# A change to a kernel

A Trainium2 kernel in raw Bass. Each change is traced through the code before it is run; then its result is given, and at the end why.

## The inputs

From the reference program:

~~~python
kernel_name = 'mk_gnn_resnorm_d2_gnn_r8_f32ec6'
~~~

The reference program's inputs, by name, type and shape:

~~~text
x: float32 [6250, 256]
src: int32 [106250]
dst: int32 [106250]
edge_weight1: float32 [106250, 1]
L0_gnn_mW1: float32 [513, 256]
L0_gnn_mb1: float32 [256]
L0_gnn_ln_g: float32 [256]
L0_gnn_ln_b: float32 [256]
L0_gnn_mW2: float32 [256, 256]
L0_gnn_mb2: float32 [256]
L0_gnn_uW1: float32 [512, 256]
L0_gnn_ub1: float32 [256]
L0_gnn_uW2: float32 [256, 256]
L0_gnn_ub2: float32 [256]
L1_gnn_W: float32 [256, 256]
L1_gnn_b: float32 [256]
~~~

## The kernel

This version passes the check below. Parts that the changes do not touch are left out, as marked.

~~~python
import concourse.bass as bass
from concourse import mybir
from contextlib import ExitStack
N = 6250
D = 256
E = 106250
P = 128
H = D // P
LN_EPS = 1e-5
QT = 4
TILES = -(-E // P)
CHUNKS = -(-TILES // P)
FULL = E // P
REST = E - FULL * P
NB = 125
BLOCKS = N // NB
QUADS = -(-(TILES + BLOCKS - 1) // QT)
VISITS = QUADS * QT
ROWS = N + NB
PAD = N
SUMROWS = 50 * P
TABLES = QT
PARTS = 3
CW = D + 1
ROUND = 1.5 * 2.0 ** 23
MAGIC = 0x5F3759DF
XSLOTS = 4
NEWTON = 3
NEWTON_OPS = 3 + 3 * NEWTON
TILE_QUADS = -(-TILES // QT)
RING = 64
# ... lines 32 to 36 left out
def gnn(nc, x, src, dst, edge_w, mW1, mb1, ln_g, ln_b, mW2, mb2, uW1, ub1, uW2, ub2, W, b, out):
# ... lines 38 to 41 left out
    p_tab = nc.dram_tensor("p_tab", (ROWS, D), f32, kind="Internal").ap()
    rec_tab = nc.dram_tensor("rec_tab", (CHUNKS * P * P, 3), f32, kind="Internal").ap()
    x1_tab = nc.dram_tensor("x1_tab", (ROWS, D), f32, kind="Internal").ap()
    loc_tab = nc.dram_tensor("loc_tab", (1, VISITS * P), bf16, kind="Internal").ap()
    wgt_tab = nc.dram_tensor("wgt_tab", (PARTS, VISITS * P), bf16, kind="Internal").ap()
    sums = [nc.dram_tensor(f"sum_{r}", (SUMROWS, D), f32, kind="Internal").ap() for r in range(TABLES)]
    with ExitStack() as ctx:
        def sb(name, shape, dt=f32):
            return ctx.enter_context(nc.sbuf_tensor(name, shape, dt))
        def sem(name):
            return ctx.enter_context(nc.semaphore(name))
        ident = sb("ident", [P, P])
# ... lines 54 to 59 left out
        b2r = sb("b2r", [P, D], bf16)
# ... lines 61 to 64 left out
        arena = sb("arena", [P, BIG_W + RING0_W + WORK_W])
# ... lines 66 to 74 left out
        vloc = sb("vloc", [P, VISITS])
        vtab = sb("vtab", [P, VISITS], i32)
        vblk, vslot, tslot = (vtab[32 * i:32 * i + 1, :] for i in range(3))
        esrc = sb("esrc", [P, CHUNKS * P], i32)
        ekey = sb("ekey", [P, CHUNKS * P])
        ekeyh = sb("ekeyh", [P, 2, CHUNKS * P], bf16)
# ... lines 81 to 90 left out
        def cut(shape, dt=f32, parts=P):
            n = 1
            for m in shape:
                n *= m
            words = n if dt != bf16 else n // 2
            ap = arena[:, at_[0]:at_[0] + words]
            at_[0] += words
            assert at_[0] <= at_[1], at_
            ap = ap if dt == f32 else ap.bitcast(dt)
            names = "abcd"[:len(shape)]
            ap = ap.rearrange(f"p ({' '.join(names)}) -> p {' '.join(names)}", **dict(zip(names, shape)))
            return ap[0:parts]
# ... lines 103 to 105 left out
        msg = cut([2, QT, D])
        tot = cut([2, QT, D])
# ... lines 108 to 113 left out
        pick = cut([2, 2, VISITS])
        vdst = cut([VISITS])
        wrest = cut([2, VISITS])
        viota = cut([VISITS])
        viota_i = cut([VISITS]).bitcast(i32)
        VCH = -(-VISITS // P)
        locv = cut([VCH, P], bf16)
        wleft = cut([VCH, P])
        wvis = cut([PARTS, VCH, P], bf16)
# ... lines 123 to 125 left out
        pxin = cut([XSLOTS, D], parts=NB)
        prow = cut([2, D], parts=NB)
        qres = cut([2, D], parts=NB)
        w1cf = cut([2, D])
# ... lines 130 to 136 stand in the diff
        blk = cut([2, TABLES, D])
        half = cut([2, 2, D])
        agg = cut([2, D])
        col = cut([2, 2 * H, P])
# ... lines 141 to 146 left out
        assert LATE + 3328 <= BIG_W + RING0_W
        u1 = cut([2 * H, D])
        u2 = cut([H, D])
        ub1b = cut([D])
        ub2b = cut([D])
        wl = cut([H, D])
# ... lines 153 to 158 stand in the diff
        dif = sb("dif", [P, 2, QT, 2])
        sidx = sb("sidx", [P, 2, QT], i32)
        bst = sb("bst", [P, 2, QT, 6])
        mom = sb("mom", [P, 2, 5, QT])
        nwt = sb("nwt", [P, 2, 4, QT])
        tnum_i = sb("tnum_i", [P, CHUNKS], i32)
# ... lines 165 to 181 left out
        ps = ctx.enter_context(nc.psum_tensor("ps", [P, 8, 512], f32))
        PM, PZ, PP, PK = 0, 2, 4, 6
        def flat(ap):
            return ap.rearrange("p a b -> p (a b)")
# ... lines 186 to 191 left out
        s_const, s_constc, s_zeroed, s_pad = sem("s_const"), sem("s_constc"), sem("s_zeroed"), sem("s_pad")
        s_edges, s_weights, s_tables = sem("s_edges"), sem("s_weights"), sem("s_tables")
        s_ends, s_tile, s_prev, s_range = sem("s_ends"), sem("s_tile"), sem("s_prev"), sem("s_range")
        s_done_g, s_count, s_blk, s_pick, s_picked, s_visit = (sem("s_done_g"), sem("s_count"), sem("s_blk"),
                                                               sem("s_pick"), sem("s_picked"), sem("s_visit"))
        s_bias, s_wpart, s_wrow, s_wtr, s_wt = sem("s_bias"), sem("s_wpart"), sem("s_wrow"), sem("s_wtr"), sem("s_wt")
        s_xload = [sem(f"s_xload{i}") for i in range(XSLOTS)]
        s_xt, s_xtev, s_pqmm, s_prow, s_q1, s_qr, s_q2, s_q3 = (
            sem("s_xt"), sem("s_xtev"), sem("s_pqmm"), sem("s_prow"), sem("s_q1"), sem("s_qr"), sem("s_q2"), sem("s_q3"))
        s_pst = [sem("s_pst0"), sem("s_pst1")]
        s_turn_pool, s_turn_dve, s_turn_act = sem("s_turn_pool"), sem("s_turn_dve"), sem("s_turn_act")
        s_down, s_flag, f_ends, f_tile, f_prev, f_range = (sem("s_down"), sem("s_flag"), sem("f_ends"), sem("f_tile"),
                                                           sem("f_prev"), sem("f_range"))
# ... lines 205 to 216 stand in the diff
                 "omm", "oadd", "res", "stat", "mom", "newt", "norm"]
        k = [{n: sem(f"b{l}_{n}") for n in BLOCK} for l in range(2)]
# ... lines 219 to 226 stand in the diff
            with eng.Fori(lo // by, hi // by) as it:
                for k_ in range(by):
                    step(it * by + k_, k_ % slots)
# ... lines 230 to 235 stand in the diff
                step(q, q % 4)
            with eng.Fori(1, hi // 4) as it:
                for k_ in range(4):
                    step(it * 4 + k_, k_)
            for q in range(hi, TILE_QUADS + 2):
                step(q, q % 4)
# ... lines 242 to 247 left out
        def inverse_root(dve, v, w, sem_, at, beside=lambda i: None):
            nc.vector.tensor_scalar(w[2].bitcast(i32), v.bitcast(i32), 1, None, ALU.logical_shift_right)\
                .then_inc(sem_, 1)
            nc.vector.tensor_scalar(w[1], v, -0.5, None, ALU.mult).then_inc(sem_, 1)
            beside(0)
            dve.wait_ge(sem_, at + 1)
            nc.vector.tensor_scalar(w[3].bitcast(i32), w[2].bitcast(i32), -1.0, float(MAGIC), ALU.mult, ALU.add)\
                .then_inc(sem_, 1)
            beside(1)
            for i in range(NEWTON):
                dve.wait_ge(sem_, at + 3 + 3 * i)
                nc.vector.tensor_tensor(w[2], w[3], w[3], ALU.mult).then_inc(sem_, 1)
                beside(2 + 3 * i)
                dve.wait_ge(sem_, at + 4 + 3 * i)
                nc.vector.tensor_tensor(w[0], w[2], w[1], ALU.mult).then_inc(sem_, 1)
                beside(3 + 3 * i)
                dve.wait_ge(sem_, at + 5 + 3 * i)
# ... lines 265 to 270 stand in the diff
        def tiles_down(eng):
            eng.wait_ge(s_flag, 1)
            return eng.value_load(down_i[0:1, 0:1], min_val=0, max_val=TILES)
        @block.sync
        def _(sp):
            sp.wait_ge(s_pad, 3)
            last, left = CHUNKS - 1, FULL - (CHUNKS - 1) * P
# ... lines 278 to 285 left out
            for dest, arr in ((w1, mW1[0:2 * D, :]), (w2, mW2)):
                sp.dma_start(dest[:, :, :], arr.rearrange("(k p) d -> p k d", p=P)).then_inc(s_weights, 16)
            for dest, row in ((w1cf[:, 0, :], mW1[2 * D:2 * D + 1, :]), (b1b[:, :], mb1), (b2f[:, 0, :], mb2)):
                row = row if len(row.shape) == 2 else row.rearrange("(a n) -> a n", a=1)
                sp.dma_start(dest, row.to_broadcast([P, D])).then_inc(s_weights, 16)
            for a, row in enumerate((ln_g, ln_b)):
# ... lines 292 to 303 stand in the diff
                             rec_tab.rearrange("(k r e) a -> r k (e a)", r=P, e=P)).then_inc(f_load, 16)
            def pq_step(q, k):
                n = q + XSLOTS - 1
                if live(n, BLOCKS):
                    if later(n, XSLOTS):
                        sp.wait_ge(s_xt, q)
                    for a, z in SPLIT:
                        sp.dma_start(pxin[a:z, (k - 1) % XSLOTS, :], x[bass.ds(n * NB + a, z - a), :])\
                            .then_inc(s_xload[(k - 1) % XSLOTS], 16)
                if live(q - 1, BLOCKS):
                    o = (k - 1) % 2
                    sp.wait_ge(s_prow, q)
# ... lines 316 to 322 stand in the diff
                    for v in range(2):
                        place_rows(v, v)
            def place_rows(v, par):
                if later(v, 2):
                    sp.wait_ge(e[0]["qexp"], 2 * (v - 1))
                sp.dma_start(lrow[0:NB, par, :], loc_tab[:, bass.ds(v * (QT * P), QT * P)].to_broadcast([NB, QT * P]))\
# ... lines 329 to 331 left out
            def store_places():
                sp.wait_ge(s_wvis, 5)
# ... lines 334 to 337 left out
                        .then_inc(s_vtab, 16)
                    sp.dma_start(row[whole * P:VISITS, :], held[0:VISITS - whole * P, whole, :]).then_inc(s_vtab, 16)
                sp.wait_ge(s_wpart, 5)
# ... lines 341 to 347 stand in the diff
            message_loop(sp, step_0)
            sp.wait_ge(e[0]["qexp"], 2 * QUADS)
            for g in range(BLOCKS // GROUP):
                for a, z in SPLIT:
                    sp.dma_start(rows[a:z, g * GROUP:(g + 1) * GROUP, 0:D], by_place(x, g)[a:z]).then_inc(s_xrows, 16)
            sp.wait_ge(e[0]["silu"], 2 * TILE_QUADS)
            for dest, arr in ((u1, uW1), (u2, uW2), (wl, W)):
# ... lines 355 to 361 stand in the diff
                for r in range(TABLES):
                    sp.dma_start(blk[:, par, r, :], sums[r][bass.ds(q * NB, P), :]).then_inc(k[0][f"load{par}"], 16)
            steps(sp, BLOCKS, 0, load_0)
# ... lines 365 to 367 left out
            for g in range(BLOCKS // GROUP):
                sp.wait_ge(k[0]["norm"], GROUP * (g + 1))
                store(g, x1_tab[0:N, :], s_x1st)
            sp.wait_ge(s_x1st, STORES)
            def load_1(q, par):
                if later(q, 2):
                    sp.wait_ge(k[1]["res"], q - 1)
                sp.dma_start(xin[:, par, :], x1_tab[bass.ds(q * NB, P), :]).then_inc(k[1][f"load{par}"], 16)
# ... lines 376 to 380 left out
            sp.wait_ge(s_out, STORES)
        @block.gpsimd
        def _(pool):
            nc.gpsimd.memset(loaded[:, 0:2, CHUNKS - 1, :].bitcast(i32), PAD).then_inc(s_pad, 2)
            nc.gpsimd.memset(loaded[:, 2, CHUNKS - 1, :], 0.0).then_inc(s_pad, 1)
            nc.gpsimd.memset(zeros[:, :], 0.0).then_inc(s_zeroed, 1)
            nc.gpsimd.memset(ident[:, :], 0.0).then_inc(s_constc, 1)
# ... lines 388 to 393 left out
            nc.gpsimd.iota(tnum_i[:, :], pattern=[[P, CHUNKS]], base=0, channel_multiplier=1).then_inc(s_constc, 1)
# ... lines 395 to 405 left out
            nc.gpsimd.tensor_copy(identh[:, :], ident[:, :]).then_inc(s_const, 1)
# ... lines 407 to 411 left out
            with pool.If(tiles_down(pool) > 0):
                pool.wait_ge(f_ready, 5)
                def place(c):
# ... lines 415 to 418 left out
                    pool.sem_inc(s_turn_pool, 1)
                    pool.indirect_dma_start(
                        out=rec_tab[:, :], out_offset=bass.IndirectOffsetOnAxis(ap=f_slot_i[:, 0:1], axis=0),
                        in_=f_slot[:, :], in_offset=None).then_inc(f_done, 16)
                place(0)
                with pool.Fori(1, W_ALL) as c:
# ... lines 425 to 431 stand in the diff
            pool.wait_ge(s_esrc, 4)
            pool.wait_ge(s_bias, 6)
            pool.wait_ge(s_q3, BLOCKS)
            pool.wait_ge(s_wrow, 16)
            def gather_0(g):
                if g >= 4:
                    pool.wait_ge(e[0]["pre"], QT * (g - 3))
                if g >= RING_QUADS:
                    pool.wait_ge(e[0]["silu"], 2 * (g - RING_QUADS + 1))
                for u in range(QT):
                    tile = g * QT + u
                    pool.indirect_dma_start(
                        out=ring0[:, tile % RING, :], out_offset=None, in_=p_tab[:, :],
                        in_offset=bass.IndirectOffsetOnAxis(ap=esrc[:, tile:tile + 1], axis=0))\
                        .then_inc(e[0][f"gat{g % 4}"], 16)
# ... lines 447 to 462 stand in the diff
            def copy_x(q, par):
                if later(q, 2):
                    pool.wait_ge(k[0]["cols"], q - 1)
                    pool.sem_inc(s_turn_pool, 1)
                nc.gpsimd.tensor_copy(xin[0:NB, par, :], rows[0:NB, bass.ds(q, 1), 0:D]
# ... lines 468 to 474 stand in the diff
                    pool.wait_ge(e[1]["agg"], tile - (RING - BEHIND) + 1)
                pool.indirect_dma_start(
                    out=ring[:, tile % RING, 0:D], out_offset=None, in_=x1_tab[:, :],
                    in_offset=bass.IndirectOffsetOnAxis(ap=esrc[:, tile:tile + 1], axis=0))\
                    .then_inc(s_ring[tile // QT % 4], 16)
            def add_bias(q, par):
                pool.wait_ge(s_mean, q + 1)
                if later(q, 2):
                    pool.wait_ge(k[1]["res"], q - 1)
                    pool.sem_inc(s_turn_pool, 1)
# ... lines 485 to 488 left out
            for q in range(4 * GROUP, 5 * GROUP):
                nc.gpsimd.tensor_scalar(rows[0:NB, q, 0:D], rows[0:NB, q, 0:D], momb[:, 1, q:q + 1],
                                        nwb[:, 3, q:q + 1], ALU.subtract, ALU.mult).then_inc(s_norm1["pool"], 1)
        @block.tensor
        def _(pe):
            pe.wait_ge(s_const, 10)
            pe.wait_ge(s_weights, 16 * 9)
# ... lines 496 to 520 left out
            pe.wait_ge(s_blk, 1)
            pe.wait_ge(s_edges, 16 * 9)
            for c in range(CHUNKS):
                pe.wait_ge(s_pick, 2 * (c + 1))
                for a in (1, 2):
                    edges = ends[:, 1, c, :] if a == 1 else loaded[:, 2, c, :]
                    for v in range(2):
                        last = nc.tensor.matmul(ps[:, 2 * a + v, 0:HV], edges, pick[:, c % 2, 0, v * HV:(v + 1) * HV],
                                                start=c == 0, stop=c == CHUNKS - 1)
                last.then_inc(s_picked, 1)
# ... lines 531 to 545 stand in the diff
                        pe.wait_ge(s_xtev, q - 1)
                    for h in range(H):
                        last = nc.tensor.transpose(ps[:, PZ + k % 2, h * P:h * P + NB],
                                                   pxin[:, k, h * P:(h + 1) * P], ident[0:NB, 0:NB])
                    last.then_inc(s_xt, 1)
                if live(q - 1, BLOCKS):
                    o = (k - 1) % 2
                    pe.wait_ge(s_xtev, q)
                    if later(q - 1, 2):
                        pe.wait_ge(s_qr, q - 2)
                    for h in range(H):
# ... lines 557 to 563 stand in the diff
                if later(q, 1):
                    pe.wait_ge(s["same"], q)
                for u in range(QT):
                    for i in range(2):
                        last = nc.tensor.matmul(ps[:, PK, u * P:(u + 1) * P],
# ... lines 569 to 571 left out
            def sum_same(q, par):
                pe.wait_ge(s["same"], q + 1)
                pe.wait_ge(s["msg"], q + 1)
# ... lines 575 to 577 left out
                last.then_inc(s["ded"], 1)
            def norm_columns(q, par):
                pe.wait_ge(s["norm"], q + 1)
                if later(q, 1):
                    pe.wait_ge(s["zev"], 2 * q)
                for h in range(H):
# ... lines 584 to 586 left out
                    last.then_inc(s["ztr"], 1)
# ... lines 588 to 684 left out
            def aggregate(q, k_):
                par = k_ % 2
                pe.load(slot_regs, vslot[:, bass.ds(q * QT, QT)])
                at = [pe.snap(reg, min_val=0, max_val=RING - 1) for reg in slot_regs]
# ... lines 689 to 733 left out
        def _(ac):
            def pq_step(q, par):
# ... lines 736 to 742 left out
                if live(q - 1, BLOCKS):
                    ac.wait_ge(s_prow, q)
                    ac.sem_inc(s_turn_act, 1)
                    nc.scalar.activation(big[0:NB, bass.ds(q - 1, 1), 0, :].rearrange("p a d -> p (a d)"),
                                         ps[0:NB, PM + 1 - par, D:2 * D], ACT.Copy).then_inc(s_q1, 1)
                if live(q - 2, BLOCKS):
                    ac.wait_ge(s_qr, q - 1)
                    ac.sem_inc(s_turn_act, 1)
# ... lines 751 to 756 stand in the diff
                ac.load([slot_reg], tslot[:, bass.ds(q, 1)])
                return ring0[:, bass.ds(ac.snap(slot_reg, min_val=0, max_val=RING - QT), QT), :]
            def silu(q, par, v, rows_):
                if v == 0:
                    ac.wait_ge(s["pre"], QT * (q + LAG) if not isinstance(q, int) else QT * min(q + LAG, QUADS))
                    if later(q, 2):
                        ac.wait_ge(s["ztr"], 2 * (q - 1))
                    ac.sem_inc(s_turn_act, 1)
                nc.scalar.activation(act[:, par, 2 * v:2 * v + 2, :], rows_[:, 2 * v:2 * v + 2, :], ACT.Silu)\
                    .then_inc(s["silu"], 1)
            def compare(q, par):
                ac.wait_ge(s["keyt"], q + 1)
                if later(q, 2):
                    ac.wait_ge(s["ded"], q - 1)
# ... lines 771 to 777 left out
            def norm_columns(q, par, h):
                ac.wait_ge(s["ztr"], 2 * q + h + 1)
                if h == 0 and later(q, 2):
                    ac.wait_ge(s["mm"], q - 1)
                nc.scalar.activation(zt[:, par, h, :], ps[:, PZ + h, :], ACT.Identity,
                                     bias=gb[:, h, 1:2], scale=gb[:, h, 0:1]).then_inc(s["zev"], 1)
            def message(q, par):
                ac.wait_ge(s["mm"], q + 1)
                if later(q, 2):
                    ac.wait_ge(s["ded"], q - 1)
                nc.scalar.activation(msg[:, par, :, 0:D],
                                     ps[:, PM:PM + 2, :].rearrange("p b (u d) -> p (b u) d", u=2), ACT.Silu)\
                    .then_inc(s["msg"], 1)
# ... lines 791 to 797 stand in the diff
            def step_0(q, k_):
                par = k_ % 2
                if live(q, TILE_QUADS):
                    rows_ = slots(q)
# ... lines 802 to 812 left out
            ac.wait_ge(s_weights, 16 * 9)
# ... lines 814 to 816 left out
            nc.scalar.activation(flat(wt[:, :, :]), ps[:, PK, :], ACT.Copy).then_inc(s_wt, 1)
# ... lines 818 to 841 left out
            def block_1(q, par):
# ... lines 843 to 849 left out
                if live(q - 1, BLOCKS):
# ... lines 851 to 854 left out
                    ac.sem_inc(s_turn_act, 1)
# ... lines 856 to 858 left out
            steps(ac, BLOCKS, 1, block_1, by=4)
            ac.wait_ge(s_shift, 2)
            for g in (2, 3):
                for q in range(g * GROUP, (g + 1) * GROUP):
                    nc.scalar.activation(rows[0:NB, q, 0:D], rows[0:NB, q, 0:D], ACT.Identity,
# ... lines 864 to 877 stand in the diff
            dve.wait_ge(s_const, 10)
            def find_ranges(sems_, at):
                ends_, tile, prev, range_ = sems_
# ... lines 881 to 883 left out
                nc.vector.tensor_scalar(thi[:, 0:2, :], thi[:, 0:2, :], 1.0 / NB, (NB - 1) / (2.0 * NB),
                                        ALU.mult, ALU.subtract).then_inc(tile, 1)
                dve.wait_ge(tile, 3)
                nc.vector.tensor_scalar(thi[:, 0:2, :], thi[:, 0:2, :], ROUND, None, ALU.add).then_inc(ends_, 1)
                dve.wait_ge(ends_, at + 1)
# ... lines 889 to 891 left out
                nc.vector.scalar_tensor_tensor(out=next_v[:, :], in0=thi[:, 3, :], scalar=1.0, in1=tnum[:, :],
                                               op0=ALU.add, op1=ALU.add).then_inc(range_, 1)
                dve.wait_ge(prev, 1)
                nc.vector.tensor_tensor(first_v[:, :], ps[:, PK, 0:CHUNKS], tnum[:, :], ALU.add).then_inc(range_, 1)
                dve.wait_ge(range_, 2)
            nc.vector.tensor_copy(viota[:, :], viota_i[:, :]).then_inc(s_ends, 1)
            find_ranges((s_ends, s_tile, s_prev, s_range), 2)
            nc.vector.tensor_tensor(down[:, 0:CHUNKS], ps[:, PK, 0:CHUNKS], thi[:, 2, :], ALU.is_gt).then_inc(s_down, 1)
# ... lines 900 to 903 left out
            nc.vector.tensor_copy(down_i[:, :], ps[:, PP, 0:1]).then_inc(s_flag, 1)
            with dve.If(tiles_down(dve) > 0):
# ... lines 906 to 920 left out
                def block_places(q):
# ... lines 922 to 931 left out
                    dve.sem_inc(f_count, 1)
# ... lines 933 to 943 left out
                dve.sem_inc(f_ready, 1)
                dve.wait_ge(f_load, 16)
                for a, whole in enumerate((ends[:, 0], ends[:, 1], loaded[:, 2])):
                    nc.vector.tensor_copy(whole.rearrange("p k e -> p (k e)"),
# ... lines 948 to 959 stand in the diff
                .then_inc(s_blk, 1)
            for c in range(CHUNKS):
                if c >= 2:
                    dve.wait_ge(s_picked, c - 1)
                nc.vector.tensor_scalar(pick[:, c % 2, 1, :], viota[:, :], next_v[:, c:c + 1], None, ALU.is_ge)\
                    .then_inc(s_pick, 1)
                dve.wait_ge(s_pick, 2 * c + 1)
# ... lines 967 to 1032 stand in the diff
                    if later(q, 2):
                        dve.wait_ge(s_pst[par], half_count(q - 2) * 32)
                        dve.wait_ge(s_q3, q - 1)
                    nc.vector.tensor_tensor(prow[:, par, :], ps[0:NB, PM + par, 0:D], b1b[0:NB, :], ALU.add)\
                        .then_inc(s_prow, 1)
                    dve.wait_ge(s_q1, q + 1)
                    nc.vector.tensor_tensor(qres[:, par, :], ps[0:NB, PM + par, D:2 * D],
                                            big[0:NB, bass.ds(q, 1), 0, :].rearrange("p a d -> p (a d)"),
                                            ALU.subtract).then_inc(s_qr, 1)
                if live(q - 1, BLOCKS):
                    o = 1 - par
                    dve.wait_ge(s_q2, q)
# ... lines 1045 to 1051 stand in the diff
                    dve.wait_ge(s["keyt"], q - 1)
                    dve.wait_ge(s["sidx"], q - 1)
                    dve.sem_inc(s_turn_dve, 1)
                nc.vector.tensor_copy(key[:, par, :], ekey[:, bass.ds(q * QT, QT)])
                nc.vector.tensor_copy(keyh[:, par, :, :], ekeyh[:, :, bass.ds(q * QT, QT)]).then_inc(s["keys"], 1)
            def one_hot(v, par):
                dve.wait_ge(s[f"loc{par}"], half_count(v) * 16)
                if later(v, 2):
                    dve.wait_ge(s["qexp"], 2 * (v - 1))
                    dve.sem_inc(s_turn_dve, 1)
# ... lines 1062 to 1077 left out
            def norm(q, par, beside):
                for u in range(QT):
                    if u % 2 == 0:
                        beside(u // 2)
                        dve.wait_ge(s["silu"], 2 * q + u // 2 + 1)
                    nc.vector.bn_stats(bst[:, par, u, :], act[:, par, u, :]).then_inc(s["bst"], 1)
                beside(2)
                dve.wait_ge(s["bst"], QT * (q + 1))
                m = mom[:, par]
                nc.vector.tensor_tensor(m[:, 0], bst[:, par, :, 1], bst[:, par, :, 4], ALU.subtract).then_inc(s["mom"], 1)
                nc.vector.tensor_tensor(m[:, 1], bst[:, par, :, 1], bst[:, par, :, 4], ALU.add).then_inc(s["mom"], 1)
                nc.vector.tensor_tensor(m[:, 2], bst[:, par, :, 2], bst[:, par, :, 5], ALU.add).then_inc(s["mom"], 1)
                dve.wait_ge(s["mom"], 7 * q + 1)
                nc.vector.scalar_tensor_tensor(out=m[:, 0], in0=m[:, 0], scalar=0.25, in1=m[:, 0],
                                               op0=ALU.mult, op1=ALU.mult).then_inc(s["mom"], 1)
                dve.wait_ge(s["mom"], 7 * q + 3)
                nc.vector.tensor_scalar(m[:, 2], m[:, 2], 1.0 / D, LN_EPS, ALU.mult, ALU.add).then_inc(s["mom"], 1)
                nc.vector.tensor_scalar(m[:, 4], m[:, 1], 0.5, None, ALU.mult).then_inc(s["mom"], 1)
                beside(3)
                dve.wait_ge(s["mom"], 7 * q + 6)
                nc.vector.tensor_tensor(m[:, 3], m[:, 2], m[:, 0], ALU.add).then_inc(s["mom"], 1)
                beside(4)
                dve.wait_ge(s["mom"], 7 * q + 7)
                inverse_root(dve, m[:, 3], [nwt[:, par, i] for i in range(4)], s["newt"], q * NEWTON_OPS,
                             lambda i: beside(i + 5))
                dve.wait_ge(s["newt"], (q + 1) * NEWTON_OPS)
                for u in range(QT):
                    last = nc.vector.tensor_scalar(act[:, par, u, :], act[:, par, u, :], m[:, 4, u:u + 1],
                                                   nwt[:, par, 3, u:u + 1], ALU.subtract, ALU.mult)
# ... lines 1107 to 1112 stand in the diff
                nc.vector.tensor_tensor_reduce(out=scr[:, u, :], in0=same[:, par, u, :], in1=lower[:, :],
                                               scale=1.0, scalar=0.0, op0=ALU.mult, op1=ALU.add,
                                               accum_out=dup[:, par, u:u + 1]).then_inc(s["dup"], 1)
            def sum_rows(q, par, part):
# ... lines 1117 to 1119 left out
                elif part == 1:
                    dve.wait_ge(s["dup"], QT * (q + 1))
                    dve.wait_ge(s["dif"], 2 * q + 1)
                    nc.vector.scalar_tensor_tensor(out=dif[:, par, :, 1], in0=dup[:, par, :], scalar=0.5,
                                                   in1=dif[:, par, :, 0], op0=ALU.is_gt, op1=ALU.mult)\
# ... lines 1125 to 1131 stand in the diff
            def step_0(q, k_):
                par = k_ % 2
                o = 1 - par
                def beside(i):
                    if live(q - 1, TILE_QUADS):
# ... lines 1137 to 1185 left out
                nc.vector.tensor_tensor(momb[:, 0], bstb[:, :, 1], bstb[:, :, 4], ALU.subtract).then_inc(t["mom"], 1)
                nc.vector.tensor_tensor(momb[:, 1], bstb[:, :, 1], bstb[:, :, 4], ALU.add).then_inc(t["mom"], 1)
                nc.vector.tensor_tensor(momb[:, 2], bstb[:, :, 2], bstb[:, :, 5], ALU.add).then_inc(t["mom"], 1)
# ... lines 1189 to 1191 left out
                nc.vector.tensor_scalar(momb[:, 1], momb[:, 1], 0.5, None, ALU.mult).then_inc(t["mom"], 1)
# ... lines 1193 to 1195 left out
                nc.vector.tensor_tensor(momb[:, 2], momb[:, 2], momb[:, 0], ALU.add).then_inc(t["mom"], 1)
# ... lines 1197 to 1288 left out
~~~

## The check

Each version is built for the chip and then run in the instruction-level simulator with its race detector on. The run must end, and the outputs must be finite and agree with the reference within bounds. A version can fail by a data race, a semaphore race, a deadlock, NaN or inf, wrong values, a read of memory that it has not written, or a refusal by the build. The simulator fills memory that was never written with NaN and refuses most reads of bytes that still belong to an earlier tile.

## Change 1, to the kernel above

~~~diff
--- before.py
+++ after.py
@@ -130,7 +130,6 @@
         w1cp = cut([PARTS, D], bf16)
         b2f = cut([3, D])
         b2p = cut([PARTS, D], bf16)
-        zeros = cut([D])
         nextp = cut([P])
         wrap = cut([P])
         region(BIG_W + RING0_W, WORK_W)
@@ -153,6 +152,7 @@
         wt = cut([H, D])
         blb = cut([D])
         scr = sb("scr", [P, QT, P])
+        zeros = scr[:, 0:D // P, :].rearrange("p a n -> p (a n)")
         key = sb("key", [P, 2, QT])
         keyh = sb("keyh", [P, 2, 2, QT], bf16)
         dup = sb("dup", [P, 2, QT])
@@ -205,12 +205,13 @@
         f_seq, f_count, f_based, f_ready, f_copied, f_done, f_load, f_back = (
             sem("f_seq"), sem("f_count"), sem("f_based"), sem("f_ready"), sem("f_copied"), sem("f_done"), sem("f_load"),
             sem("f_back"))
-        s_xrows, s_x1st, s_out, s_ones = sem("s_xrows"), sem("s_x1st"), sem("s_out"), sem("s_ones")
+        s_xrows, s_x1st, s_out, s_ones, s_padrows = (sem("s_xrows"), sem("s_x1st"), sem("s_out"), sem("s_ones"),
+                                                     sem("s_padrows"))
         s_slots, s_esrct, s_esrc = sem("s_slots"), sem("s_esrct"), sem("s_esrc")
         s_vtr, s_wvis, s_vtab, s_late = sem("s_vtr"), sem("s_wvis"), sem("s_vtab"), sem("s_late")
         s_ring = [sem(f"s_ring{i}") for i in range(4)]
         EDGE = [["gat0", "gat1", "gat2", "gat3", "loc0", "loc1", "wgt0", "wgt1", "hott", "keyt", "apart", "same", "dup", "dif", "sidx", "qexp", "pre",
-                 "keys", "silu", "bst", "mom", "newt", "norm", "ztr", "zev", "mm", "msg", "ded", "tot", "added"],
+                 "keys", "silu", "bst", "mom", "newt", "norm", "ztr", "zev", "mm", "msg", "ded", "tot", "added0", "added1", "added2", "added3"],
                 ["hot", "agg", "acc"]]
         e = [{n: sem(f"e{l}_{n}") for n in EDGE[l]} for l in range(2)]
         BLOCK = ["load0", "load1", "xcopy", "half", "agg", "cnt", "cols", "colev", "hmm", "hpre", "hid", "hcols", "hcolev",
@@ -219,8 +220,8 @@
         s_mean, s_biased, s_shift = sem("s_mean"), sem("s_biased"), sem("s_shift")
         s_norm1 = {n: sem(f"s_norm1_{n}") for n in ("dve", "act", "pool")}
         block = ctx.enter_context(nc.Block())
-        def steps(eng, n, lag, step, ahead=0, by=2, slots=2):
-            lo = max(4, (lag + 3) // by * by)
+        def steps(eng, n, lag, step, ahead=0, by=2, slots=2, first=4):
+            lo = max(first, (lag + 3) // by * by)
             hi = (n - ahead) // by * by
             for q in range(-ahead, lo):
                 step(q, q % slots)
@@ -230,6 +231,7 @@
             for q in range(hi, n + lag):
                 step(q, q % slots)
         AHEAD = LAG + 2
+        PLACES_AT, WTR_AT = 28, 8
         def message_loop(eng, step):
             hi = (TILE_QUADS - LAG) // 4 * 4
             for q in range(-AHEAD, 4):
@@ -265,6 +267,9 @@
                 nc.vector.scalar_tensor_tensor(out=w[3], in0=w[0], scalar=1.5, in1=w[3], op0=ALU.add, op1=ALU.mult)\
                     .then_inc(sem_, 1)
                 beside(4 + 3 * i)
+        def zero_sums(eng, table):
+            eng.dma_start(table.rearrange("(p a) d -> p a d", p=P),
+                          zeros[:, :].unsqueeze(1).to_broadcast([P, SUMROWS // P, D])).then_inc(s_tables, 16)
         def visit_blocks(eng, q, regs):
             eng.load(regs, vblk[:, bass.ds(q * QT, QT)])
             return [eng.snap(reg, min_val=0, max_val=BLOCKS - 1) for reg in regs]
@@ -292,12 +297,12 @@
                 for h in range(H):
                     sp.dma_start(gb[:, h, a:a + 1], row[h * P:(h + 1) * P].rearrange("(p a) -> p a", a=1))\
                         .then_inc(s_weights, 16)
-            sp.wait_ge(s_zeroed, 1)
-            for t in sums:
-                sp.dma_start(t.rearrange("(p a) d -> p a d", p=P),
-                             zeros[:, :].unsqueeze(1).to_broadcast([P, SUMROWS // P, D])).then_inc(s_tables, 16)
-            for t in (p_tab, x1_tab):
-                sp.dma_start(t[N:ROWS, :], zeros[0:NB, :]).then_inc(s_tables, 16)
+            def zero_tables():
+                sp.wait_ge(s_zeroed, 1)
+                for t in (p_tab, x1_tab):
+                    sp.dma_start(t[N:ROWS, :], zeros[0:NB, :]).then_inc(s_padrows, 16)
+                for t in sums[0:TABLES // 2]:
+                    zero_sums(sp, t)
             with sp.If(tiles_down(sp) > 0):
                 sp.wait_ge(f_done, 16 * W_ALL)
                 sp.dma_start(f_sorted.rearrange("p (k e) -> p k e", k=CHUNKS),
@@ -316,7 +321,9 @@
                     for a, z in SPLIT:
                         sp.dma_start(p_tab[bass.ds((q - 1) * NB + a, z - a), :], prow[a:z, o, :])\
                             .then_inc(s_pst[o], 16)
-                if isinstance(q, int) and q == 0:
+                if isinstance(q, int) and q == -1:
+                    zero_tables()
+                if isinstance(q, int) and q == PLACES_AT:
                     store_places()
                 if isinstance(q, int) and q == BLOCKS - 4:
                     sp.wait_ge(s_vtab, 16 * 2 * (1 + PARTS))
@@ -341,7 +348,7 @@
                 sp.dma_start(big[NB:P, :, :, :].rearrange("p j k d -> p j (k d)"),
                              w1cp[0:PARTS, :, :].rearrange("p k d -> p (k d)").unsqueeze(1)
                              .to_broadcast([PARTS, BLOCKS, PARTS * D])).then_inc(s_wrow, 16)
-            steps(sp, BLOCKS, 1, pq_step, ahead=XSLOTS - 1, by=XSLOTS, slots=XSLOTS)
+            steps(sp, BLOCKS, 1, pq_step, ahead=XSLOTS - 1, by=XSLOTS, slots=XSLOTS, first=32)
             def step_0(q, k_):
                 if live(q + LAG + 2, QUADS) and not (isinstance(q, int) and q + LAG < 0):
                     place_rows(q + LAG + 2, (k_ + LAG) % 2)
@@ -355,7 +362,8 @@
                 sp.dma_start(dest[:, :, :], arr.rearrange("(k p) d -> p k d", p=P)).then_inc(s_late, 16)
             for dest, row in ((ub1b, ub1), (ub2b, ub2), (blb, b)):
                 sp.dma_start(dest[:, :], row.rearrange("(a n) -> a n", a=1).to_broadcast([P, D])).then_inc(s_late, 16)
-            sp.wait_ge(e[0]["added"], 16 * QT * TILE_QUADS)
+            for u in range(QT):
+                sp.wait_ge(e[0][f"added{u}"], 16 * TILE_QUADS)
             def load_0(q, par):
                 if later(q, 2):
                     sp.wait_ge(k[0]["half"], q - 1)
@@ -425,7 +433,7 @@
                     pool.wait_ge(f_done, 16 * c)
                     pool.sem_inc(s_turn_pool, 1)
                     place(c)
-            pool.wait_ge(s_tables, 16 * (TABLES + 2))
+            pool.wait_ge(s_padrows, 16 * 2)
             for par in (0, 1):
                 pool.wait_ge(s_pst[par], 32 * BLOCKS // 2)
             pool.wait_ge(s_vtab, 16 * 2 * (1 + PARTS))
@@ -447,16 +455,18 @@
             def add(q, par):
                 pool.wait_ge(e[0]["tot"], q + 1)
                 pool.wait_ge(e[0]["sidx"], q + 1)
-                if q >= 1:
-                    pool.wait_ge(e[0]["added"], q * (16 * QT))
                 for u in range(QT):
+                    if q >= 1:
+                        pool.wait_ge(e[0][f"added{u}"], q * 16)
                     pool.indirect_dma_start(
                         out=sums[u][:, :], in_=tot[:, par, u, :], in_offset=None,
                         out_offset=bass.IndirectOffsetOnAxis(ap=sidx[:, par, u:u + 1], axis=0),
-                        compute_op=ALU.add).then_inc(e[0]["added"], 16)
+                        compute_op=ALU.add).then_inc(e[0][f"added{u}"], 16)
             for q in range(-LAG - 1, TILE_QUADS + 2):
                 if q + LAG + 1 < TILE_QUADS:
                     gather_0(q + LAG + 1)
+                if q == 2:
+                    pool.wait_ge(s_tables, 16 * TABLES)
                 if q >= 2:
                     add(q - 2, q % 2)
             pool.wait_ge(s_xrows, STORES)
@@ -468,7 +478,7 @@
                                       .rearrange("p a d -> p (a d)")).then_inc(k[0]["xcopy"], 1)
             steps(pool, BLOCKS, 0, copy_x)
             pool.wait_ge(s_x1st, STORES)
-            pool.wait_ge(s_tables, 16 * (TABLES + 2))
+            pool.wait_ge(s_tables, 16 * TABLES)
             pool.wait_ge(s_esrc, 1)
             for tile in range(TILE_QUADS * QT):
                 if tile >= RING - BEHIND:
@@ -531,15 +541,19 @@
             for c in range(CHUNKS):
                 last = nc.tensor.transpose(ps[:, PK + c // 4, c % 4 * P:(c % 4 + 1) * P], ends[:, 0, c, :], ident[:, :])
             last.then_inc(s_esrct, 1)
-            for n, (rows_, bank) in enumerate(((vloc[:, :], PM), (wrest[:, 1, :], PP))):
-                pe.wait_ge(s_visit, (2, 5)[n])
+            def by_visit(rows_, bank):
                 for c in range(VCH):
                     m = min(P, VISITS - c * P)
                     last = nc.tensor.transpose(ps[0:m, bank + c // 4, c % 4 * P:(c % 4 + 1) * P],
                                                rows_[:, c * P:c * P + m], ident[:, :])
                 last.then_inc(s_vtr, 1)
-            pe.wait_ge(s_wvis, 1)
+            pe.wait_ge(s_visit, 2)
+            by_visit(vloc[:, :], PP)
             def pq_step(q, k):
+                if isinstance(q, int) and q == WTR_AT:
+                    pe.wait_ge(s_visit, 5)
+                    pe.wait_ge(s_esrc, 2)
+                    by_visit(wrest[:, 1, :], PK)
                 if live(q, BLOCKS):
                     pe.wait_ge(s_xload[k], (q // XSLOTS + 1) * 32)
                     if later(q, 2):
@@ -557,7 +571,7 @@
                         last = nc.tensor.matmul(ps[0:NB, PM + o, :], pcol[:, o, h, 0:NB], w1[:, h:2 * H:H, :],
                                                 start=h == 0, stop=h == H - 1)
                     last.then_inc(s_pqmm, 1)
-            steps(pe, BLOCKS, 1, pq_step, by=XSLOTS, slots=XSLOTS)
+            steps(pe, BLOCKS, 1, pq_step, by=XSLOTS, slots=XSLOTS, first=12)
             s = e[0]
             def keys(q, par):
                 pe.wait_ge(s["keys"], q + 1)
@@ -751,6 +765,8 @@
                     nc.scalar.activation(big[0:NB, bass.ds(q - 2, 1), 1, :].rearrange("p a d -> p (a d)"),
                                          qres[:, par, :], ACT.Copy).then_inc(s_q2, 1)
             steps(ac, BLOCKS, 2, pq_step, by=4)
+            for t in sums[TABLES // 2:TABLES]:
+                zero_sums(ac, t)
             s = e[0]
             slot_reg = ac.alloc_register("act_slot")
             def slots(q):
@@ -791,7 +807,9 @@
             def total(q, par):
                 ac.wait_ge(s["ded"], q + 1)
                 if later(q, 2):
-                    ac.wait_ge(s["added"], (q - 1) * (16 * QT))
+                    for u in range(QT):
+                        ac.wait_ge(s[f"added{u}"], (q - 1) * 16)
+                    ac.sem_inc(s_turn_act, 1)
                 nc.scalar.activation(tot[:, par, :, :],
                                      ps[:, PM:PM + 2, :].rearrange("p b (u d) -> p (b u) d", u=2), ACT.Copy)\
                     .then_inc(s["tot"], 1)
@@ -864,14 +882,6 @@
                                          bias=shiftb[:, q:q + 1], scale=nwb[:, 3, q:q + 1]).then_inc(s_norm1["act"], 1)
         @block.vector
         def _(dve):
-            def split(first, rest, parts, sem_, at):
-                left = [first, *rest]
-                nc.vector.tensor_copy(parts[0], first).then_inc(sem_, 1)
-                for i in range(PARTS - 1):
-                    dve.wait_ge(sem_, at + 2 * i + 1)
-                    nc.vector.tensor_tensor(left[i + 1], left[i], parts[i], ALU.subtract).then_inc(sem_, 1)
-                    dve.wait_ge(sem_, at + 2 * i + 2)
-                    nc.vector.tensor_copy(parts[i + 1], left[i + 1]).then_inc(sem_, 1)
             dve.wait_ge(s_edges, 16 * 9)
             nc.vector.tensor_copy(ends[:, :, :, :], loaded[:, 0:2].bitcast(i32)).then_inc(s_ends, 1)
             dve.wait_ge(s_ends, 1)
@@ -948,12 +958,38 @@
                                           f_sorted.rearrange("p (c a) -> p c a", a=3)[:, :, a]).then_inc(f_ends, 1)
                 dve.wait_ge(f_ends, 3)
                 find_ranges((f_ends, f_tile, f_prev, f_range), 3)
+            def split(first, rest, parts, sem_):
+                left = [first, *rest]
+                yield nc.vector.tensor_copy(parts[0], first).then_inc(sem_, 1)
+                for i in range(PARTS - 1):
+                    dve.wait_ge(sem_, 2 * i + 1)
+                    yield nc.vector.tensor_tensor(left[i + 1], left[i], parts[i], ALU.subtract).then_inc(sem_, 1)
+                    dve.wait_ge(sem_, 2 * i + 2)
+                    yield nc.vector.tensor_copy(parts[i + 1], left[i + 1]).then_inc(sem_, 1)
+            def weight_rows():
+                dve.wait_ge(s_weights, 16 * 9)
+                yield from split(w1cf[:, 0, :], [w1cf[:, 1, :], w1cf[:, 0, :]], [w1cp[:, i, :] for i in range(PARTS)],
+                                 s_wpart)
+                yield from split(b2f[:, 0, :], [b2f[:, 1, :], b2f[:, 2, :]], [b2p[:, i, :] for i in range(PARTS)],
+                                 s_bias)
+                dve.wait_ge(s_bias, 5)
+                yield nc.vector.tensor_scalar(b2f[:, 0, :], b2p[:, 0, :], ident[:, 0:1], None, ALU.mult)\
+                    .then_inc(s_range, 1)
+                dve.wait_ge(s_range, 3)
+                yield nc.vector.scalar_tensor_tensor(out=b2f[:, 1, :], in0=b2p[:, 1, :], scalar=ident[:, 1:2],
+                                                     in1=b2f[:, 0, :], op0=ALU.mult, op1=ALU.add).then_inc(s_range, 1)
+                dve.wait_ge(s_range, 4)
+                yield nc.vector.scalar_tensor_tensor(out=b2r[:, :], in0=b2p[:, 2, :], scalar=ident[:, 2:3],
+                                                     in1=b2f[:, 1, :], op0=ALU.mult, op1=ALU.add).then_inc(s_bias, 1)
+            weights_ = weight_rows()
             HV = VISITS // 2
             for c in range(CHUNKS):
                 if c >= 2:
                     dve.wait_ge(s_count, c - 1)
                 nc.vector.tensor_scalar(pick[:, c % 2, 0, :], viota[:, :], next_v[:, c:c + 1], None, ALU.is_ge)\
                     .then_inc(s_done_g, 1)
+                if c >= 1:
+                    next(weights_, None)
             dve.wait_ge(s_count, CHUNKS)
             nc.vector.tensor_tensor(vdst[:, :].rearrange("p (a v) -> p a v", a=2),
                                     viota[:, :].rearrange("p (a v) -> p a v", a=2), ps[:, 0:2, 0:HV], ALU.subtract)\
@@ -967,66 +1003,67 @@
                 nc.vector.scalar_tensor_tensor(out=pick[:, c % 2, 0, :], in0=viota[:, :], scalar=first_v[:, c:c + 1],
                                                in1=pick[:, c % 2, 1, :], op0=ALU.is_ge, op1=ALU.subtract)\
                     .then_inc(s_pick, 1)
-            dve.wait_ge(s_blk, 1)
-            nc.vector.tensor_copy(vblk[:, :], vdst[0:1, :]).then_inc(s_blk, 1)
-            dve.wait_ge(s_blk, 2)
-            nc.vector.tensor_tensor(viota[:, :], viota[:, :], vdst[:, :], ALU.subtract).then_inc(s_slots, 1)
-            dve.wait_ge(s_slots, 1)
-            nc.vector.tensor_scalar(wrest[:, 0, :], viota[:, :], 1.0 / RING, (RING - 1) / (2.0 * RING),
-                                    ALU.mult, ALU.subtract).then_inc(s_slots, 1)
-            dve.wait_ge(s_slots, 2)
-            nc.vector.tensor_scalar(wrest[:, 0, :], wrest[:, 0, :], ROUND, None, ALU.add).then_inc(s_slots, 1)
-            dve.wait_ge(s_slots, 3)
-            nc.vector.tensor_scalar(wrest[:, 0, :], wrest[:, 0, :], ROUND, None, ALU.subtract).then_inc(s_slots, 1)
-            dve.wait_ge(s_slots, 4)
-            nc.vector.scalar_tensor_tensor(out=vslot[:, :], in0=wrest[32:33, 0, :], scalar=float(-RING),
-                                           in1=viota[32:33, :], op0=ALU.mult, op1=ALU.add).then_inc(s_slots, 1)
-            dve.wait_ge(s_slots, 5)
-            dve.wait_ge(s_picked, CHUNKS)
+                if c >= 1:
+                    next(weights_, None)
+                    next(weights_, None)
             def picked(a):
                 return ps[:, 2 * a:2 * a + 2, 0:HV]
             def halves(ap):
                 return ap.rearrange("p (a v) -> p a v", a=2)
+            dve.wait_ge(s_blk, 1)
+            dve.wait_ge(s_picked, CHUNKS)
             nc.vector.scalar_tensor_tensor(out=halves(vloc[:, :]), in0=halves(vdst[:, :]), scalar=float(-NB),
                                            in1=picked(1), op0=ALU.mult, op1=ALU.add).then_inc(s_visit, 1)
             nc.vector.tensor_copy(halves(wrest[:, 0, :]), picked(2)).then_inc(s_visit, 1)
-            dve.wait_ge(s_visit, 2)
-            nc.vector.tensor_scalar(pick[:, 0, 0, :], vloc[:, :], 0.0, None, ALU.is_ge).then_inc(s_visit, 1)
-            dve.wait_ge(s_visit, 3)
-            nc.vector.scalar_tensor_tensor(out=pick[:, 0, 1, :], in0=vloc[:, :], scalar=float(NB), in1=pick[:, 0, 0, :],
-                                           op0=ALU.is_lt, op1=ALU.mult).then_inc(s_visit, 1)
-            dve.wait_ge(s_visit, 4)
-            nc.vector.tensor_tensor(wrest[:, 1, :], wrest[:, 0, :], pick[:, 0, 1, :], ALU.mult).then_inc(s_visit, 1)
-            dve.wait_ge(s_weights, 16 * 9)
-            dve.wait_ge(s_esrct, 1)
-            nc.vector.tensor_copy(esrc[:, :], flat(ps[:, PK:PK + 2, :])[:, 0:CHUNKS * P]).then_inc(s_esrc, 1)
-            nc.vector.tensor_copy(ekey[:, :], flat(ps[:, PK:PK + 2, :])[:, 0:CHUNKS * P]).then_inc(s_esrc, 1)
-            dve.wait_ge(s_esrc, 2)
-            nc.vector.tensor_copy(ekeyh[:, 0, :], ekey[:, :]).then_inc(s_esrc, 1)
-            dve.wait_ge(s_esrc, 3)
-            nc.vector.tensor_tensor(ekeyh[:, 1, :], ekey[:, :], ekeyh[:, 0, :], ALU.subtract).then_inc(s_esrc, 1)
+            for _ in weights_:
+                pass
             def by_visit(bank):
                 return flat(ps[:, bank:bank + 2, :])[:, 0:VCH * P].rearrange("p (c n) -> p c n", c=VCH)
-            dve.wait_ge(s_vtr, 1)
-            nc.vector.tensor_copy(locv[:, :, :], by_visit(PM)).then_inc(s_wvis, 1)
-            dve.wait_ge(s_vtr, 2)
-            nc.vector.tensor_copy(wvis[:, 0], by_visit(PP)).then_inc(s_wvis, 1)
-            dve.wait_ge(s_wvis, 2)
-            nc.vector.tensor_tensor(wleft[:, :, :], by_visit(PP), wvis[:, 0], ALU.subtract).then_inc(s_wvis, 1)
-            dve.wait_ge(s_wvis, 3)
-            nc.vector.tensor_copy(wvis[:, 1], wleft[:, :, :]).then_inc(s_wvis, 1)
-            dve.wait_ge(s_wvis, 4)
-            nc.vector.tensor_tensor(wvis[:, 2], wleft[:, :, :], wvis[:, 1], ALU.subtract).then_inc(s_wvis, 1)
-            split(w1cf[:, 0, :], [w1cf[:, 1, :], w1cf[:, 0, :]], [w1cp[:, i, :] for i in range(PARTS)], s_wpart, 0)
-            split(b2f[:, 0, :], [b2f[:, 1, :], b2f[:, 2, :]], [b2p[:, i, :] for i in range(PARTS)], s_bias, 0)
-            dve.wait_ge(s_bias, 5)
-            nc.vector.tensor_scalar(b2f[:, 0, :], b2p[:, 0, :], ident[:, 0:1], None, ALU.mult).then_inc(s_range, 1)
-            dve.wait_ge(s_range, 3)
-            nc.vector.scalar_tensor_tensor(out=b2f[:, 1, :], in0=b2p[:, 1, :], scalar=ident[:, 1:2], in1=b2f[:, 0, :],
-                                           op0=ALU.mult, op1=ALU.add).then_inc(s_range, 1)
-            dve.wait_ge(s_range, 4)
-            nc.vector.scalar_tensor_tensor(out=b2r[:, :], in0=b2p[:, 2, :], scalar=ident[:, 2:3], in1=b2f[:, 1, :],
-                                           op0=ALU.mult, op1=ALU.add).then_inc(s_bias, 1)
+            def visit_tables():
+                dve.wait_ge(s_visit, 2)
+                yield nc.vector.tensor_scalar(pick[:, 0, 0, :], vloc[:, :], 0.0, None, ALU.is_ge).then_inc(s_visit, 1)
+                dve.wait_ge(s_visit, 3)
+                yield nc.vector.scalar_tensor_tensor(out=pick[:, 0, 1, :], in0=vloc[:, :], scalar=float(NB),
+                                                     in1=pick[:, 0, 0, :], op0=ALU.is_lt, op1=ALU.mult)\
+                    .then_inc(s_visit, 1)
+                dve.wait_ge(s_visit, 4)
+                yield nc.vector.tensor_tensor(wrest[:, 1, :], wrest[:, 0, :], pick[:, 0, 1, :], ALU.mult)\
+                    .then_inc(s_visit, 1)
+                dve.wait_ge(s_esrct, 1)
+                yield nc.vector.tensor_copy(esrc[:, :], flat(ps[:, PK:PK + 2, :])[:, 0:CHUNKS * P]).then_inc(s_esrc, 1)
+                yield nc.vector.tensor_copy(ekey[:, :], flat(ps[:, PK:PK + 2, :])[:, 0:CHUNKS * P]).then_inc(s_esrc, 1)
+                dve.wait_ge(s_vtr, 1)
+                yield nc.vector.tensor_copy(locv[:, :, :], by_visit(PP)).then_inc(s_wvis, 1)
+                dve.wait_ge(s_esrc, 2)
+                yield nc.vector.tensor_copy(ekeyh[:, 0, :], ekey[:, :]).then_inc(s_esrc, 1)
+                dve.wait_ge(s_esrc, 3)
+                yield nc.vector.tensor_tensor(ekeyh[:, 1, :], ekey[:, :], ekeyh[:, 0, :], ALU.subtract)\
+                    .then_inc(s_esrc, 1)
+                dve.wait_ge(s_blk, 1)
+                yield nc.vector.tensor_copy(vblk[:, :], vdst[0:1, :]).then_inc(s_blk, 1)
+                dve.wait_ge(s_vtr, 2)
+                yield nc.vector.tensor_copy(wvis[:, 0], by_visit(PK)).then_inc(s_wvis, 1)
+                dve.wait_ge(s_wvis, 2)
+                yield nc.vector.tensor_tensor(wleft[:, :, :], by_visit(PK), wvis[:, 0], ALU.subtract).then_inc(s_wvis, 1)
+                dve.wait_ge(s_wvis, 3)
+                yield nc.vector.tensor_copy(wvis[:, 1], wleft[:, :, :]).then_inc(s_wvis, 1)
+                dve.wait_ge(s_wvis, 4)
+                yield nc.vector.tensor_tensor(wvis[:, 2], wleft[:, :, :], wvis[:, 1], ALU.subtract).then_inc(s_wvis, 1)
+                dve.wait_ge(s_blk, 2)
+                yield nc.vector.tensor_tensor(viota[:, :], viota[:, :], vdst[:, :], ALU.subtract).then_inc(s_slots, 1)
+                dve.wait_ge(s_slots, 1)
+                yield nc.vector.tensor_scalar(wrest[:, 0, :], viota[:, :], 1.0 / RING, (RING - 1) / (2.0 * RING),
+                                              ALU.mult, ALU.subtract).then_inc(s_slots, 1)
+                dve.wait_ge(s_slots, 2)
+                yield nc.vector.tensor_scalar(wrest[:, 0, :], wrest[:, 0, :], ROUND, None, ALU.add).then_inc(s_slots, 1)
+                dve.wait_ge(s_slots, 3)
+                yield nc.vector.tensor_scalar(wrest[:, 0, :], wrest[:, 0, :], ROUND, None, ALU.subtract)\
+                    .then_inc(s_slots, 1)
+                dve.wait_ge(s_slots, 4)
+                yield nc.vector.scalar_tensor_tensor(out=vslot[:, :], in0=wrest[32:33, 0, :], scalar=float(-RING),
+                                                     in1=viota[32:33, :], op0=ALU.mult, op1=ALU.add)\
+                    .then_inc(s_slots, 1)
+            visits_ = visit_tables()
             def pq_step(q, par):
                 if live(q, BLOCKS):
                     dve.wait_ge(s_pqmm, q + 1)
@@ -1045,7 +1082,11 @@
                     nc.vector.tensor_tensor(big[0:NB, bass.ds(q - 1, 1), 2, :].rearrange("p a d -> p (a d)"),
                                             qres[:, o, :], big[0:NB, bass.ds(q - 1, 1), 1, :]
                                             .rearrange("p a d -> p (a d)"), ALU.subtract).then_inc(s_q3, 1)
-            steps(dve, BLOCKS, 1, pq_step, by=4)
+                if isinstance(q, int):
+                    next(visits_, None)
+            steps(dve, BLOCKS, 1, pq_step, by=4, first=20)
+            assert next(visits_, None) is None
+            dve.wait_ge(s_slots, 5)
             s = e[0]
             def stage_keys(q, par):
                 if later(q, 2):
@@ -1107,6 +1148,9 @@
                 last.then_inc(s["norm"], 1)
             def count_before(q, par, u):
                 if u == 0:
+                    if isinstance(q, int) and q == 0:
+                        dve.wait_ge(s_tables, 16 * TABLES)
+                        dve.wait_ge(s_padrows, 16 * 2)
                     dve.wait_ge(s["same"], q + 1)
                     if later(q, 1):
                         dve.wait_ge(s["dup"], QT * q)
@@ -1125,7 +1169,9 @@
                         .then_inc(s["dif"], 1)
                 else:
                     if later(q, 2):
-                        dve.wait_ge(s["added"], (q - 1) * (16 * QT))
+                        for u in range(QT):
+                            dve.wait_ge(s[f"added{u}"], (q - 1) * 16)
+                        dve.sem_inc(s_turn_dve, 1)
                     dve.wait_ge(s["dif"], 2 * q + 2)
                     nc.vector.tensor_tensor(sidx[:, par, :], dif[:, par, :, 1], key[:, par, :], ALU.add)\
                         .then_inc(s["sidx"], 1)
~~~

### Trace

1. Hunks in order.
 - `zeros` leaves the arena and becomes a view of `scr[:, 0:2, :]`.
 - `s_padrows` is new. `added` splits into `added0..3`.
 - `steps` gains `first`. `PLACES_AT, WTR_AT = 28, 8`. `zero_sums` is new.
 - SP: `zero_tables` runs at q=-1, `store_places` at q=28, with `first=32`; the late wait covers four `added{u}`.
 - Pool: waits on `s_padrows` 32, on `s_tables` 64 at q=2, and per-table waits in `add`.
 - PE: `vloc` transposes go to PP (banks 4,5); `wrest` transposes go to PK (6,7) inside pq step 8; the wait on `s_wvis` is removed; `first=12`.
 - ACT: zeroes two sum tables after pq; `total` has four waits and a turn increment.
 - DVE: `split`, `weight_rows` and `visit_tables` become generators woven into other loops; `count_before` and `sum_rows` gain waits.

2. Constants. TILES = 831, CHUNKS = 7, BLOCKS = 50, QUADS = ceil(880/4) = 220, VISITS = 880, VCH = 7, HV = 440, TILE_QUADS = 208.

3. Does every generator run out? `weight_rows` yields 5+5+3 = 13. The first loop takes 6, the second offers 12, and `for _ in weights_` drains the rest. `visit_tables` yields 18. DVE `first=20` gives integer q 0..19, so yield i runs at q=i-1 and the last at q=17. q=48..50 get None, so the assertion holds.

4. Loop bounds. SP: lo=32, hi=47//4*4=44, so -3..31, Fori 8..10, then 44..50; q=-1, 28 and 46 are all integers. PE: 0..11, Fori 3..11, 48..50; q=8 is an integer. DVE: 0..19, Fori 5..11, 48..50. All starts are multiples of 4, so slot phases are unchanged.

5. Is `zeros` legal and written first? `scr` is [P,4,128], so two rows give 256 = D words. Pool's memset increments `s_zeroed`, and SP waits for it at q=-1. ACT's `zero_sums` has no such wait. Its order comes through SP: the x load for n=3 is issued at q=0, after that wait; PE waits on `s_xload[3]`, DVE on `s_pqmm`, ACT on `s_prow`. That chain precedes ACT's DMAs.

6. Can `scr` be overwritten while a zeroing DMA reads it? The printed writer is `count_before`; at q==0,u==0 it waits `s_tables` 64 and `s_padrows` 32. Increments are 2 DMAs on SP plus 2 on ACT (64) and 2 on SP (32). Only full totals are awaited, which matches the Trainium skill's DMA page: a shared semaphore proves landing only at the full count. Other users of `scr` in left-out lines cannot be seen.

7. Could that DVE wait deadlock? ACT issues its DMAs after its pq steps, which need PE's and DVE's pq work, already past. Pool's wait at q=2 depends on the same DMAs. No cycle.

8. Sum tables. Zeroing precedes `add(0)` through Pool's `s_tables` wait, and the SP loads follow `added{u}` at 16*208. In `add(q)`, table u waits 16q before its next accumulate, so one accumulate per table is in flight, as the DMA page requires for accumulates on the same bytes. `total(2)` rewrites parity 0 after all four reach 16, when add(0) has finished; add(1) for u cannot increment before that. `sidx` has the same four waits. For q=207 the wait is 206*16, consistent.

9. Pad rows: `gather_0` reads p_tab row N after `s_padrows` 32. The same wait precedes the layer-1 gathers.

10. PSUM PP. Banks 4,5 hold `picked(2)`, read by the copy that brings `s_visit` to 2; PE waits for 2 and then transposes `vloc` there. Does DVE read unwritten partitions? Chunk 6 writes m=112 partitions in bank 5, columns 256..383; the earlier pick matmuls filled columns 0..439 on all 128. The bytes are initialised.

11. PZ and PM for pq. Bank 2,3 contents `picked(1)` are read by `s_visit` 1, covered by the wait for 2. `s_wvis` 1 formerly protected `locv` in PM; `locv` is now in PP, which the printed pq code never writes, so the removal leaves nothing open there.

12. PSUM PK. At PE q=8 the waits are `s_visit` 5 (yield 3, DVE q=2) and `s_esrc` 2 (yield 5, q=4); both PSUM readers of the source transposes are then done. DVE q=4 needs `s_pqmm` 5, issued in PE step 5. Yield 10 at DVE q=9 waits `s_vtr` 2, issued before PE step 8's own work. No circular wait. Bank 7 columns 256..383 were fully written by the seventh `ends` transpose, so partitions 112..127 hold data.

13. Later PE writes to PP and PK in the message loop. PE's last pq step waits `s_qr` 48, which DVE raises after q=17. DVE's queue is strict FIFO, and the passing code itself signals groups by their last instruction, so those PSUM reads precede.

14. Buffers of the visit chain. `viota` is changed in place at yield 14, after both pick loops; `vdst` is unmodified. `wrest[:,0]` is rewritten at yield 15, after yield 3 reads it; PE reads only `wrest[:,1]`. `pick` is rewritten after `s_picked` 7. RAW waits remain on each link (`s_visit`, `s_esrc`, `s_wvis`, `s_slots`). `wleft`→`wvis2` waits 4.

15. Does pq collide with the still-live visit buffers in the arena? The visit run is 3520+880+1760+880+880+448+896+1344 = 10608 words; the pq scratch cuts follow, with lines 123-125 left out. pxin was already loaded without a wait on those tables, and SP already read `locv`/`wvis` beside pq in the old order. The printed lines show no overlap. Pool's gathers wait `s_q3` 50, `s_vtab`, `s_bias` 6 and `s_wrow`, all after the last visit yield on DVE's queue.

16. SP at q=28 waits `s_wvis` 5 (DVE q=12) and `s_wpart` 5; loads up to block 31 are already issued, so DVE reaches q=12. `s_vtab` is awaited at q=46.

17. Late consumers: `vblk` at yield 9, with `s_blk` 2 awaited at yield 14; `vslot` is waited by `s_slots` 5 before the DVE message loop. PE's `s_qr` wait puts both before PE's loads. `b2r` completes before pq.

18. Four added semaphores stay below the 256 on the core, of which some are reserved, by the printed names. The new turn increments have no printed waiter.

19. Weighing: no fault is met in the printed lines. The riskiest access is ACT's unguarded read of `zeros` in `scr`, closed before by SP's `s_zeroed` wait chain and after by `dve.wait_ge(s_tables, 16 * TABLES)`. Remaining risk lies in unseen uses of `scr` and unseen arena lines. The forecast is a pass.

Verdict before the run: it passes the check (chance of passing: 80 in 100).

### Result

The version passed the check. It also gave the right result on a Trainium2 chip.

## Why change 1 passed

A near version failed with a data race:

~~~text
RaceCondition: Single-core race (core 0)
WRITE(arena) without proper synchronization with prior op READ(arena) that updates s_tables to 64, but this WRITE only waited on s_tables >= 32. The prior op is SDMA packets on HWDGE queue of Activation (qActDynamicHW) engines 0,1,2,3,4,5,6,7,8,9,10,11,12,13,14,15 (#1 on engine 0).
Prior Instruction I-17707 : ACT DMACopy out=[dt.float32@sum_3_set:[[256, 6400], [1, 1], [1, 256]]] in=[dt.float32@arena_set+40176:[[45824, 128], [0, 50], [1, 256]]] queue=qActDynamicHW mode=Copy oob_is_err=True cce_op=AluOpType.bypass single_packet=False ant_dge_precooked=False  update:S[s_tables]+=16
[cut]
~~~

From that version to this one:

~~~diff
--- before.py
+++ after.py
@@ -131,5 +131,4 @@
         b2f = cut([3, D])
         b2p = cut([PARTS, D], bf16)
-        zeros = cut([D])
         nextp = cut([P])
         wrap = cut([P])
@@ -154,4 +153,5 @@
         blb = cut([D])
         scr = sb("scr", [P, QT, P])
+        zeros = scr[:, 0:D // P, :].rearrange("p a n -> p (a n)")
         key = sb("key", [P, 2, QT])
         keyh = sb("keyh", [P, 2, 2, QT], bf16)
@@ -1149,4 +1149,7 @@
             def count_before(q, par, u):
                 if u == 0:
+                    if isinstance(q, int) and q == 0:
+                        dve.wait_ge(s_tables, 16 * TABLES)
+                        dve.wait_ge(s_padrows, 16 * 2)
                     dve.wait_ge(s["same"], q + 1)
                     if later(q, 1):
~~~

The riskiest place is the source of the zeroing DMAs. ACT issues its two `zero_sums` only after its pq steps, so they can still be reading `zeros` when later phases begin.

The near version kept `zeros = cut([D])` in the arena. Its message names an ACT DMA into `sum_3`, reading `arena` and bringing `s_tables` to 64, and an arena write known to follow only `s_tables >= 32`. The writer is cut off. Likely it is a message-phase write to reused arena words. Which one cannot be told, since much of the arena layout is left out, and no printed wait on `s_tables` names 32.

This version makes `zeros` a view of `scr`, so arena reuse no longer touches the source. The next printed writer of `scr` after the memset is `count_before`, which at q 0, u 0 runs `dve.wait_ge(s_tables, 16 * TABLES)` and `dve.wait_ge(s_padrows, 16 * 2)`. Those are the full totals: four DMAs give 64, two give 32. The deciding rule is the message's: a write must be synchronized with the prior read, here by a wait for the full count. The Trainium skill's DMA page agrees that only the full count shows completion. Before the reads, `sp.wait_ge(s_zeroed, 1)` precedes the x loads from block 3 on, which ACT's pq work needs.

The trace in hindsight. The forecast was right. Step 6 decided it, with step 5 for the first write of `zeros`.

Step 3, "drains the rest", is false: of 13 yields the first loop takes 6 and the second the other 7 of its 12 offers, so nothing remains. Step 15, "all after the last visit yield on DVE's queue", is false: `s_bias` reaches 6 before the pq loop, and `s_vtab` and `s_wrow` are raised by SP's DMAs. `s_q3` at 50 alone gives that order, and the conclusion stands.

Steps 6 and 15 rested partly on left-out lines: other uses of `scr` and the arena layout. The simulator pass settles that its checks found no race there; the chip's right result is a separate run.

To carry over. When late DMAs read a constant kept in shared scratch, find the next writer of those bytes and check that it waits for the full count of every such DMA, on all issuing queues.
